# A change to a kernel

A Trainium2 kernel in Tile for eight cores. Each change is traced through the code before it is run; then its result is given, and at the end why.

## The reference

~~~python
import numpy as np
import jax
import jax.numpy as jnp
def _softmax(x, axis=-1):
    return jax.nn.softmax(x, axis=axis)
def _gelu(x):
    return jax.nn.gelu(x, approximate=True)
def _silu(x):
    return jax.nn.silu(x)
def _sigmoid(x):
    return jax.nn.sigmoid(x)
def _layernorm(x, axis=-1, eps=1e-5):
    m = jnp.mean(x, axis=axis, keepdims=True)
    v = jnp.var(x, axis=axis, keepdims=True)
    return (x - m) / jnp.sqrt(v + eps)
def _scatter_add(tgt, idx, src, axis=0):
    return tgt.at[idx].add(src)
def _segment_sum(src, seg, n):
    return jax.ops.segment_sum(src, seg, n)
kernel_name = 'mk_conv_preact_d1_conv_nhwc64_9be2af'
def setup_float32(seed: int = 0):
    np.random.seed(seed)
    _w = jnp.asarray
    def _rec_inputs():
        import jax
        import jax.numpy as jnp
        _gk = jax.random.key(0)
        x = -0.0001246 + 0.9999 * jax.random.normal(jax.random.fold_in(_gk, 1), (8192, 9, 9, 64), jnp.float32)
        return x
    x = _rec_inputs()
    def _L0_conv_setup():
        import jax, jax.numpy as jnp
        import numpy as np
        WS, STRIDE, GRID, HW = (3, 2, 4, 9)
        HEADS, HEAD_DIM, DIM = (4, 16, 64)
        INNER = HEADS * HEAD_DIM
        BATCH = 8192
        _RI = (np.arange(GRID) * STRIDE)[:, None] + np.arange(WS)[None, :]
        _coords = np.array([[x, y] for x in range(WS) for y in range(WS)])
        _REL = _coords[None, :, :] - _coords[:, None, :] + (WS - 1)
        key = jax.random.key(0)
        ks = jax.random.split(key, 6)
        return {'x': jax.random.normal(ks[0], (BATCH, HW, HW, DIM), jnp.float32), 'w_qkv': jax.random.normal(ks[1], (3 * INNER, DIM), jnp.float32) * 0.05, 'pos_embedding': jax.random.normal(ks[2], (2 * WS - 1, 2 * WS - 1), jnp.float32), 'w1': jax.random.normal(ks[3], (DIM // 2, INNER), jnp.float32) * 0.05, 'b1': jnp.zeros((DIM // 2,), jnp.float32), 'ln_g': jnp.ones((DIM // 2,), jnp.float32), 'ln_b': jnp.zeros((DIM // 2,), jnp.float32), 'w2': jax.random.normal(ks[4], (DIM, DIM // 2), jnp.float32) * 0.05, 'b2': jnp.zeros((DIM,), jnp.float32)}
    _L0_conv_all = _L0_conv_setup()
    _L0_conv_in = {k: v for k, v in _L0_conv_all.items() if k in ('w_qkv', 'pos_embedding', 'w1', 'b1', 'ln_g', 'ln_b', 'w2', 'b2', )}
    del _L0_conv_all
    return {
        "x": x,
        "L0_conv_w_qkv": _L0_conv_in["w_qkv"],
        "L0_conv_pos_embedding": _L0_conv_in["pos_embedding"],
        "L0_conv_w1": _L0_conv_in["w1"],
        "L0_conv_b1": _L0_conv_in["b1"],
        "L0_conv_ln_g": _L0_conv_in["ln_g"],
        "L0_conv_ln_b": _L0_conv_in["ln_b"],
        "L0_conv_w2": _L0_conv_in["w2"],
        "L0_conv_b2": _L0_conv_in["b2"],
    }
def reference_float32(x, L0_conv_w_qkv, L0_conv_pos_embedding, L0_conv_w1, L0_conv_b1, L0_conv_ln_g, L0_conv_ln_b, L0_conv_w2, L0_conv_b2):
    import jax
    import jax.numpy as jnp
    def _L0_conv_ref(x, w_qkv, pos_embedding, w1, b1, ln_g, ln_b, w2, b2):
        import jax, jax.numpy as jnp
        import numpy as np
        WS, STRIDE, GRID, HW = (3, 2, 4, 9)
        HEADS, HEAD_DIM, DIM = (4, 16, 64)
        INNER = HEADS * HEAD_DIM
        BATCH = 8192
        _RI = (np.arange(GRID) * STRIDE)[:, None] + np.arange(WS)[None, :]
        _coords = np.array([[x, y] for x in range(WS) for y in range(WS)])
        _REL = _coords[None, :, :] - _coords[:, None, :] + (WS - 1)
        b = x.shape[0]
        ri = jnp.asarray(_RI)
        rel0 = jnp.asarray(_REL[..., 0])
        rel1 = jnp.asarray(_REL[..., 1])
        qkv = jnp.einsum('bhwc,oc->bhwo', x, w_qkv)
        win = qkv[:, ri[:, None, :, None], ri[None, :, None, :], :]
        win = win.reshape(b, GRID * GRID, WS * WS, 3 * INNER)
        q, k, v = jnp.split(win, 3, axis=-1)
        def to_heads(t):
            return t.reshape(b, GRID * GRID, WS * WS, HEADS, HEAD_DIM).transpose(0, 3, 1, 2, 4)
        q, k, v = (to_heads(q), to_heads(k), to_heads(v))
        bias = pos_embedding[rel0, rel1]
        attn = jnp.einsum('bhwid,bhwjd->bhwij', q, k) * HEAD_DIM ** (-0.5) + bias
        attn = jax.nn.softmax(attn, axis=-1)
        out = jnp.einsum('bhwij,bhwjd->bhwid', attn, v)
        outf = out.transpose(0, 3, 1, 4, 2).reshape(b, WS * WS * INNER, GRID * GRID)
        tmp = outf.reshape(b, INNER, WS, WS, GRID, GRID).transpose(0, 4, 5, 2, 3, 1)
        canvas = jnp.zeros((b, HW, HW, INNER), out.dtype)
        canvas = canvas.at[:, ri[:, None, :, None], ri[None, :, None, :], :].add(tmp)
        h1 = jnp.einsum('bhwc,oc->bhwo', canvas, w1) + b1
        mu = jnp.mean(h1, -1, keepdims=True)
        var = jnp.var(h1, -1, keepdims=True)
        h1 = (h1 - mu) * jax.lax.rsqrt(var + 1e-05) * ln_g + ln_b
        h1 = jax.nn.gelu(h1, approximate=False)
        return jnp.einsum('bhwc,oc->bhwo', h1, w2) + b2
    def _gn(v, G=32, eps=1e-5):
        B_, H_, W_, C_ = v.shape
        g = v.reshape(B_, H_, W_, G, C_ // G)
        m = jnp.mean(g, axis=(1, 2, 4), keepdims=True)
        s = jnp.var(g, axis=(1, 2, 4), keepdims=True)
        return ((g - m) / jnp.sqrt(s + eps)).reshape(v.shape)
    def _ln_c(v, eps=1e-6):
        m = jnp.mean(v, axis=-1, keepdims=True)
        s = jnp.var(v, axis=-1, keepdims=True)
        return (v - m) / jnp.sqrt(s + eps)
    def _ln_t(v, eps=1e-5):
        m = jnp.mean(v, axis=-1, keepdims=True)
        s = jnp.var(v, axis=-1, keepdims=True)
        return (v - m) / jnp.sqrt(s + eps)
    def _to_tokens(v):
        B_, H_, W_, C_ = v.shape
        return v.reshape(B_, H_ * W_, C_)
    def _from_tokens(t, like):
        return t.reshape(like.shape)
    x = x + _L0_conv_ref(_gn(x), L0_conv_w_qkv, L0_conv_pos_embedding, L0_conv_w1, L0_conv_b1, L0_conv_ln_g, L0_conv_ln_b, L0_conv_w2, L0_conv_b2)
    return x
_drawn_inputs = setup_float32
def setup_float32(seed=0):
    import zlib
    import numpy as np
    out = dict(_drawn_inputs(seed))
    spreads = {'L0_conv_b1': (0.0, 0.1),
     'L0_conv_ln_g': (1.0, 0.2),
     'L0_conv_ln_b': (0.0, 0.442),
     'L0_conv_b2': (0.0, 0.1)}
    factors = {}
    for name, (base, spread) in spreads.items():
        noise = np.random.default_rng([zlib.crc32(name.encode()), seed]).standard_normal(out[name].shape)
        drawn = base * np.exp(spread * noise) if base else spread * noise
        out[name] = jnp.asarray(drawn.astype(out[name].dtype))
    for name, factor in factors.items():
        out[name] = (out[name] * factor).astype(out[name].dtype)
    return out
def setup_inputs():
    return {k: jnp.asarray(v).astype(jnp.bfloat16) for k, v in setup_float32(0).items()}
def reference(**inputs):
    out = reference_float32(**{k: v.astype(jnp.float32) for k, v in inputs.items()})
    return jax.tree.map(lambda v: v.astype(jnp.bfloat16), out)
~~~

## The kernel

This version passes the check below. Lines that stand in the diff are not repeated here, as marked.

~~~python
import numpy as np
import concourse.bass as bass
from concourse import mybir
from concourse.libnrt import PhysicalAddress
from concourse.replica_groups import get_dma_mask_from_physical, logical_to_physical_core_id
BF = mybir.dt.bfloat16
F32 = mybir.dt.float32
ACT = mybir.ActivationFunctionType
ALU = mybir.AluOpType
AX = mybir.AxisListType
NCORE = 8
T = 128
NT = 8
BLK = 32
SAFE_LO = 2.0 ** -40
SAFE_HI = 2.0 ** 60
BIAS_MAX = 40.0
def input_shard_spec():
    return {}
def _consts():
    c = {}
    c["ident"] = np.eye(128, dtype=np.float32)
    p = np.arange(128)
    sec, ch = p // 64, p % 64
    same = (ch[:, None] // 2 == ch[None, :] // 2).astype(np.float32)
    c["gsum0"] = same * (sec[:, None] == 0)
    c["gsum1"] = same
    blk = (p[:, None] // 32 == p[None, :] // 32).astype(np.float32)
    c["mean32"] = blk / 32.0
    c["cent32"] = np.eye(128, dtype=np.float32) - blk / 32.0
    z = np.zeros((108, 16, 64), np.float32)
    for m in range(16):
        for h in range(4):
            z[27 * h:27 * h + 27, m, 16 * h + m] = 1.0
    c["zden"] = z.reshape(108, 1024)
    oh = np.zeros((25, 36, 27), np.float32)
    mk = np.zeros((27, 36), np.float32)
    for gx in range(4):
        for r in range(3):
            for s in range(3):
                col = gx * 9 + r * 3 + s
                for rj in range(3):
                    for sj in range(3):
                        j = rj * 9 + 2 * gx + sj
                        oh[(rj - r + 2) * 5 + (sj - s + 2), col, j] = 1.0
                        mk[j, col] = 1.0
    c["oneh"] = oh.reshape(25, 972)
    c["wmask"] = mk
    w = np.zeros((128, 9, 2, 2, 2, 2), np.float32)
    for q in range(128):
        hd = q % 64
        for i in range(9):
            rs = (64 * i + hd) % 9
            r, s = rs // 3, rs % 3
            for dr in range(2):
                for ds in range(2):
                    yp, xp = r - 2 * dr, s - 2 * ds
                    if yp in (0, 1) and xp in (0, 1) and not (dr == 0 and r == 2) and not (ds == 0 and s == 2):
                        w[q, i, dr, ds, yp, xp] = 1.0
    c["w1mask"] = w.reshape(128, 144)
    return c
class K:
    pass
def _setup(tc, nc, ins, k, pool, spool, pp, dpool):
    cn = _consts()
    def const(name):
        a = cn[name]
        d = nc.inline_tensor(a, name="cst_" + name)
        t = pool.tile(list(a.shape), BF, name="c_" + name)
        nc.gpsimd.dma_start(out=t[:], in_=d[:, :])
        return t
    k.ident = const("ident")
    k.gsum0 = const("gsum0")
    k.gsum1 = const("gsum1")
    k.mean32 = const("mean32")
    cent = const("cent32")
    k.zden = const("zden")
    oneh = const("oneh")
    wmask = const("wmask")
    w1mask = const("w1mask")
    wq, w1, w2 = ins["L0_conv_w_qkv"], ins["L0_conv_w1"], ins["L0_conv_w2"]
    wqs = pool.tile([64, 3, 64], BF, name="wqs")
# ... lines 83 to 89 stand in the diff
        nc.vector.memset(wb[:], 0.0)
        nc.vector.tensor_copy(out=wb[0:64, 0:64], in_=pt[0:64, 0, 0:64])
        nc.vector.tensor_copy(out=wb[64:128, 64:128], in_=pt[64:128, 0, 0:64])
# ... lines 93 to 99 stand in the diff
    dr = dpool.tile([576, 32], BF, name="w1rep")
    nc.sync.dma_start(out=dr[:, :].rearrange("(c r) o -> c r o", r=9), in_=w1r[:])
    gt = pool.tile([128, 9, 32], BF, name="w1gat")
    for hf in range(2):
        nc.sync.dma_start(out=gt[64 * hf:64 * hf + 64], in_=dr[:, :].rearrange("(i p) o -> p i o", p=64))
    k.w4 = pool.tile([128, 9, 16, 32], BF, name="w4")
    for i in range(9):
        nc.vector.tensor_tensor(
            out=k.w4[:, i], in0=gt[:, i:i + 1, :].to_broadcast([128, 16, 32]),
            in1=w1mask[:, 16 * i:16 * i + 16, None].to_broadcast([128, 16, 32]), op=ALU.mult)
    w2s = pool.tile([64, 32], BF, name="w2s")
# ... lines 111 to 117 stand in the diff
        nc.vector.tensor_copy(out=k.w2bd[32 * cl:32 * cl + 32, 64 * cl:64 * cl + 64], in_=pt2[32 * cl:32 * cl + 32, 0, 0:64])
    vb = pool.tile([128, 3], BF, name="vb")
# ... lines 120 to 126 stand in the diff
    nc.vector.tensor_copy(out=k.vec[:, 1:3], in_=vb[:, 1:3])
    nc.vector.memset(k.vec[:, 3:4], 1e-5)
    k.b1c, k.lng, k.lnb, k.eps = (k.vec[:, j:j + 1] for j in range(4))
    k.b2 = pool.tile([128, 64], BF, name="b2")
# ... lines 131 to 137 stand in the diff
    k.biasv = pool.tile([27, 36], F32, name="biasv")
    nc.vector.tensor_copy(out=k.biasv[:], in_=pe[0:27, 0, 0:36])
    ef = pool.tile([27, 36], F32, name="ef")
    nc.scalar.activation(out=ef[:], in_=k.biasv[:], func=ACT.Exp)
    k.expb = pool.tile([108, 36], BF, name="expb")
    eb = pool.tile([27, 36], BF, name="eb")
    nc.vector.tensor_tensor(out=eb[:], in0=ef[:], in1=wmask[:], op=ALU.mult)
    for h in range(4):
        nc.sync.dma_start(out=k.expb[27 * h:27 * h + 27], in_=eb[:])
    k.safe = pool.tile([128, 144], F32, name="safe")
    nc.gpsimd.memset(k.safe[:], 1.0)
    k.kbd = []
    k.vbd = []
    k.xt = []
    for j in range(2):
        kb = pool.tile([128, 216 * 32 + 640], BF, name=f"kbd{j}")
        nc.gpsimd.memset(kb[:].bitcast(mybir.dt.uint32), 0)
        k.kbd.append(kb)
        vb_ = pool.tile([108, 2, 2, 4, 2, 64, 4], BF, name=f"vbd{j}")
        nc.vector.memset(vb_[:].rearrange("p a b c d e f -> p (a b c d e f)").bitcast(mybir.dt.uint32), 0)
        k.vbd.append(vb_)
        x_ = pool.tile([128, 64, T], BF, name=f"xt{j}")
        nc.gpsimd.memset(x_[:, 45:64].rearrange("p a b -> p (a b)").bitcast(mybir.dt.uint32), 0)
# ... lines 161 to 262 stand in the diff
                for gyy in range(2):
# ... lines 264 to 412 stand in the diff
    phys = logical_to_physical_core_id(arm.logical - rank, arm.node_id_4)
    pa = PhysicalAddress.from_phys(phys, node_id=arm.node_id_4)
    return rank, pa, get_dma_mask_from_physical(arm.pa.phys, phys)
def _mask_of(arm, rank):
    src = logical_to_physical_core_id(arm.logical - arm.logical % NCORE + rank, arm.node_id_4)
    dst = logical_to_physical_core_id(arm.logical - arm.logical % NCORE, arm.node_id_4)
    return get_dma_mask_from_physical(src, dst)
def _exchange(tc, nc, cc, j, obuf, recv, outf, last):
    for arm in tc.SwitchCoreId([mybir.EngineType.Pool]):
        rank, pa, mask = _chip_root(arm)
        if rank:
            if True:
                a, e = CHUNKS[j]
                cc.remote_dma(recv[j][rank - 1], obuf[j][:], remote_sem=cc.sems[j], pid=pa.pnc,
                              routing_id=pa.rid, dma_engine_mask=mask)
        else:
            if j == 0:
                cc.wait_entry_barrier(synchronizes=[recv[0][:]])
            for c in ([j - 1] if j else []) + ([j] if last else []):
                a, e = CHUNKS[c]
                inc = sum(bin(_mask_of(arm, r)).count("1") for r in range(1, NCORE))
                cc.wait_inc(cc.sems[c], inc, acquire=[recv[c][:]])
                for r in range(1, NCORE):
                    nc.gpsimd.dma_start(out=outf[r * NT * T + a * T:r * NT * T + e * T, :], in_=recv[c][r - 1])
def kernel(tc, ins, outs):
    from contextlib import ExitStack
    nc = tc.nc
    pid = nc.sync.partition_id()
    k = K()
    with ExitStack() as es, nc.allow_low_precision(reason="bf16 storage"):
        _pools(tc, es, k)
        x2 = ins["x"][:, :, :, :].rearrange("b h w c -> b (h w c)")
        outf = outs[0][:, :, :, :].rearrange("b h w c -> b (h w c)")
        pdr = es.enter_context(tc.tile_pool(name="pdr", bufs=1, space=bass.MemoryType.DRAM))
# ... lines 447 to 453 stand in the diff
            j = [c for c, (a, e) in enumerate(CHUNKS) if a <= t < e][0]
            a, e = CHUNKS[j]
            nc.sync.dma_start(out=outf[t * T:t * T + T, :], in_=xt[:])
# ... lines 457 to 470 stand in the diff
~~~

## The check

Each version is built for the chip and then run in the instruction-level simulator with its race detector on. The run must end, and the outputs must be finite and agree with the reference within bounds. A version can fail by a data race, a semaphore race, a deadlock, NaN or inf, wrong values, a read of memory that it has not written, or a refusal by the build. The simulator fills memory that was never written with NaN and refuses most reads of bytes that still belong to an earlier tile. Tile gives a tile its slot at its first write; tiles of one tag take their slots in the order in which the code first writes them, while other ready work may be reordered; a deadlock over slots is found when the kernel is built.

## Change 1, to the kernel above

~~~diff
--- before.py
+++ after.py
@@ -83,7 +83,7 @@
     nc.sync.dma_start(out=wqs[:], in_=wq[:, :].rearrange("(t o) c -> o t c", t=3))
     k.wbd = []
     for t in range(3):
-        pt = pp.tile([128, 2, 1024], BF, name="ptw", tag="g")
+        pt = pp.tile([128, 2, 1024], BF, name="ptw", tag="h")
         nc.tensor.transpose(pt[0:64, 0, 0:64], wqs[:, t, :], k.ident[0:64, 0:64])
         nc.tensor.transpose(pt[64:128, 0, 0:64], wqs[:, t, :], k.ident[0:64, 0:64])
         wb = pool.tile([128, 128], BF, name=f"wbd{t}")
@@ -93,7 +93,7 @@
         k.wbd.append(wb)
     w1s = pool.tile([32, 64], BF, name="w1s")
     nc.sync.dma_start(out=w1s[:], in_=w1[:, :])
-    pw = pp.tile([128, 2, 512], F32, name="pw1", tag="g")
+    pw = pp.tile([128, 2, 512], F32, name="pw1", tag="h")
     nc.tensor.matmul(pw[0:64, 0, 0:32], lhsT=w1s[:], rhs=cent[0:32, 0:32], start=True, stop=True)
     w1r = pool.tile([64, 9, 32], BF, name="w1r")
     nc.vector.tensor_copy(out=w1r[:], in_=pw[0:64, 0:1, 0:32].to_broadcast([64, 9, 32]))
@@ -111,7 +111,7 @@
     nc.sync.dma_start(out=w2s[:], in_=w2[:, :])
     k.w2bd = pool.tile([128, 256], BF, name="w2bd")
     nc.vector.memset(k.w2bd[:], 0.0)
-    pt2 = pp.tile([128, 2, 1024], BF, name="ptw2", tag="g")
+    pt2 = pp.tile([128, 2, 1024], BF, name="ptw2", tag="h")
     for cl in range(4):
         nc.tensor.transpose(pt2[32 * cl:32 * cl + 32, 0, 0:64], w2s[:], k.ident[0:64, 0:64])
     for cl in range(4):
@@ -120,7 +120,7 @@
     for j, nm in enumerate(("L0_conv_b1", "L0_conv_ln_g", "L0_conv_ln_b")):
         for cl in range(4):
             nc.scalar.dma_start(out=vb[32 * cl:32 * cl + 32, j:j + 1], in_=ins[nm][:].unsqueeze(1))
-    pb = pp.tile([128, 2, 512], F32, name="pb", tag="g")
+    pb = pp.tile([128, 2, 512], F32, name="pb", tag="h")
     nc.tensor.matmul(pb[:, 0, 0:1], lhsT=cent[:], rhs=vb[:, 0:1], start=True, stop=True)
     k.vec = pool.tile([128, 4], F32, name="vec")
     nc.vector.tensor_copy(out=k.vec[:, 0:1], in_=pb[:, 0, 0:1])
@@ -131,7 +131,7 @@
     nc.sync.dma_start(out=k.b2[:], in_=ins["L0_conv_b2"][:].unsqueeze(0).to_broadcast([128, 64]))
     pos = pool.tile([25, 1], BF, name="pos")
     nc.sync.dma_start(out=pos[:], in_=ins["L0_conv_pos_embedding"][:, :].rearrange("a b -> (a b)").unsqueeze(1))
-    pe = pp.tile([128, 2, 512], F32, name="pe", tag="g")
+    pe = pp.tile([128, 2, 512], F32, name="pe", tag="h")
     for col in range(36):
         nc.tensor.matmul(pe[0:27, 0, col:col + 1], lhsT=oneh[:, 27 * col:27 * col + 27],
                          rhs=pos[:], start=True, stop=True)
@@ -161,102 +161,140 @@
         k.xt.append(x_)
     nc.scalar.preload_act_table_set("natural_log_exp_and_others")
     k.blkno = 0
-def _front(nc, k, t, xsrc):
-    st = K()
-    st.x = k.px.tile([T, 5184], BF, name="x")
-    nc.sync.dma_start(out=st.x[:], in_=xsrc)
-    xt = k.xt[t % 2]
-    st.xn = xt
-    xv = st.x[:].rearrange("p (a c) -> p a c", c=64)
-    for c0 in range(0, 45, 16):
-        n = min(16, 45 - c0)
-        pt = k.pg.tile([128, 2, 1024], BF, name="pt", tag="g")
+class _Tile:
+    def __init__(self, tc, nc, k, t, xsrc):
+        self.tc, self.nc, self.k, self.t, self.xsrc = tc, nc, k, t, xsrc
+        self.xt = k.xt[t % 2]
+    def load(self):
+        self.x = self.k.px.tile([T, 5184], BF, name="x", tag="x")
+        self.nc.sync.dma_start(out=self.x[:], in_=self.xsrc)
+    def transpose(self, u):
+        nc, k = self.nc, self.k
+        c0 = 8 * u
+        n = min(8, 45 - c0)
+        xv = self.x[:].rearrange("p (a c) -> p a c", c=64)
+        pt = k.pg.tile([128, 1024], BF, name="pt", tag="g")
         for j in range(n):
-            q = c0 + j
             for s in range(2):
-                nc.tensor.transpose(pt[64 * s:64 * s + 64, j // 8, (j % 8) * 128:(j % 8) * 128 + 128], xv[:, q + 36 * s, :], k.ident[:])
-        nc.vector.tensor_copy(out=xt[:, c0:c0 + n, :], in_=pt[:].rearrange("p a b -> p (a b)")[:, 0:n * 128].rearrange("p (a b) -> p a b", b=128))
-    yield st
-    ps = k.pg.tile([128, 2, 512], F32, name="pstat", tag="g")
-    for q in range(45):
-        nc.tensor.matmul(ps[:, 0, 0:T], lhsT=(k.gsum0 if q < 9 else k.gsum1)[:], rhs=xt[:, q, :], start=(q == 0), stop=(q == 44))
-    m = k.psm.tile([128, T], BF, name="m")
-    nc.scalar.activation(out=m[:], in_=ps[:, 0, 0:T], func=ACT.Copy, scale=1.0 / 162.0)
-    for c0 in range(0, 45, 9):
-        nc.vector.tensor_tensor(out=xt[:, c0:c0 + 9], in0=xt[:, c0:c0 + 9], in1=m[:, None, :].to_broadcast([128, 9, T]), op=ALU.subtract)
-        sq = k.psm.tile([128, 9, T], BF, name="sq")
-        nc.gpsimd.tensor_tensor(out=sq[:], in0=xt[:, c0:c0 + 9], in1=xt[:, c0:c0 + 9], op=ALU.mult)
-        for j in range(9):
-            q = c0 + j
-            nc.tensor.matmul(ps[:, 1, 0:T], lhsT=(k.gsum0 if q < 9 else k.gsum1)[:], rhs=sq[:, j, :], start=(q == 0), stop=(q == 44))
-    yield st
-    lv = k.psm.tile([128, T], F32, name="lv")
-    nc.scalar.activation(out=lv[:], in_=ps[:, 1, 0:T], func=ACT.Ln, scale=1.0 / 162.0, bias=k.eps)
-    rs = k.psm.tile([128, T], BF, name="rs")
-    nc.scalar.activation(out=rs[:], in_=lv[:], func=ACT.Exp, scale=-0.5)
-    for c0 in range(0, 45, 15):
-        nc.vector.tensor_tensor(out=xt[:, c0:c0 + 15], in0=xt[:, c0:c0 + 15], in1=rs[:, None, :].to_broadcast([128, 15, T]), op=ALU.mult)
-    nc.gpsimd.tensor_tensor(out=xv, in0=xv, in1=k.b2[:, None, :].to_broadcast([128, 81, 64]), op=ALU.add)
-    st.g = k.pgl.tile([128, T, 25], BF, name="g")
-    yield st
-def _qk(nc, k, st, b):
-    bk = K()
-    bk.q = k.pq.tile([128, 45, 32], BF, name="q")
-    kk = k.pk.tile([128, 45, 32], BF, name="k")
-    bk.kbd = k.kbd[k.blkno % 2]
-    bk.vbd = k.vbd[k.blkno % 2]
-    k.blkno += 1
-    xb = st.xn[:, 0:45].rearrange("p q (m b n) -> p q m b n", m=2, b=4)[:, :, :, b]
-    def mm(pt, bank, which, c0):
-        nc.tensor.matmul(pt[:, bank, 0:480].rearrange("p (q m n) -> p q m n", m=2, n=16), lhsT=k.wbd[which][:],
-                         rhs=xb[:, c0:c0 + 15], start=True, stop=True)
-    pq = k.pg.tile([128, 2, 512], F32, name="pq", tag="g")
-    mm(pq, 0, 0, 0)
-    mm(pq, 1, 0, 15)
-    nc.scalar.activation(out=bk.q[:, 0:30].rearrange("p (a q) i -> p a (q i)", a=2), in_=pq[:, :, 0:480], func=ACT.Copy)
-    pk = k.pg.tile([128, 2, 512], F32, name="pk", tag="g")
-    mm(pk, 0, 1, 0)
-    mm(pk, 1, 1, 15)
-    nc.vector.tensor_copy(out=kk[:, 0:30].rearrange("p (a q) i -> p a (q i)", a=2), in_=pk[:, :, 0:480])
-    pr = k.pg.tile([128, 2, 512], F32, name="pr", tag="g")
-    mm(pr, 0, 1, 30)
-    mm(pr, 1, 0, 30)
-    nc.vector.tensor_copy(out=kk[:, 30:45].rearrange("p q i -> p (q i)"), in_=pr[:, 0, 0:480])
-    nc.scalar.activation(out=bk.q[:, 30:45].rearrange("p q i -> p (q i)"), in_=pr[:, 1, 0:480], func=ACT.Copy)
-    kd = bk.kbd[:, 0:216 * 32].rearrange("p (g h f) -> p g h f", g=2, h=4)
-    kf = kk[:].rearrange("p q i -> p (q i)")
-    for h in range(4):
-        for s in range(2):
-            p0 = 64 * s + 16 * h
-            src = kf[p0:p0 + 16, 0:864]
-            src = bass.AP(tensor=src.tensor, offset=src.offset, ap=[list(src.ap[0]), [576, 2], [1, 864]])
-            nc.sync.dma_start(out=kd[p0:p0 + 16, :, h], in_=src)
-    return bk
-def _v(nc, k, st, bk, b):
-    vs = k.pv.tile([90, 4, 2, 64, 4], BF, name="vs")
-    xp = st.xn[:].rearrange("p q (m i) -> p (q m) i", m=2)
-    for n0 in range(0, 16, 8):
-        pt = k.pg.tile([128, 2, 512], F32, name="pv", tag="g")
-        for n in range(8):
-            nc.tensor.matmul(pt[:, n // 4].rearrange("p (s c f) -> p s c f", s=2, c=4)[:, :, n % 4],
-                             lhsT=xp[:, :, 16 * b + n0 + n], rhs=k.wbd[2][:], start=True, stop=True)
-        a0 = n0 // 4
-        nc.vector.tensor_copy(
-            out=vs[:, a0:a0 + 2].rearrange("p a s f c -> p (a s) c f"),
-            in_=pt[0:90].rearrange("p a (s c f) -> p (a s) c f", s=2, c=4))
-    for gyy in range(2):
+                nc.tensor.transpose(pt[64 * s:64 * s + 64, j * 128:j * 128 + 128], xv[:, c0 + j + 36 * s, :], k.ident[:])
+        nc.vector.tensor_copy(out=self.xt[:, c0:c0 + n, :], in_=pt[:, 0:n * 128].rearrange("p (a b) -> p a b", b=128))
+    def _stat(self, src):
+        nc, k = self.nc, self.k
+        ps = k.ph.tile([128, 2, 512], F32, name="pstat", tag="h")
+        for q in range(45):
+            nc.tensor.matmul(ps[:, 0, 0:T], lhsT=(k.gsum0 if q < 9 else k.gsum1)[:], rhs=src(q), start=(q == 0), stop=(q == 44))
+        return ps
+    def mean(self):
+        ps = self._stat(lambda q: self.xt[:, q, :])
+        self.m = self.k.psm.tile([128, T], BF, name="m")
+        self.nc.scalar.activation(out=self.m[:], in_=ps[:, 0, 0:T], func=ACT.Copy, scale=1.0 / 162.0)
+    def centre(self, u):
+        nc, k = self.nc, self.k
+        c0 = 9 * u
+        xs = self.xt[:, c0:c0 + 9]
+        nc.vector.tensor_tensor(out=xs, in0=xs, in1=self.m[:, None, :].to_broadcast([128, 9, T]), op=ALU.subtract)
+        if u < 4:
+            dst = self.x[:, 1152 * u:1152 * u + 1152].rearrange("p (q i) -> p q i", i=T)
+        else:
+            self.sq = k.psq.tile([128, 9, T], BF, name="sq")
+            dst = self.sq[:]
+        nc.gpsimd.tensor_tensor(out=dst, in0=xs, in1=xs, op=ALU.mult)
+    def var(self):
+        nc, k = self.nc, self.k
+        ps = self._stat(lambda q: self.x[:, 128 * q:128 * q + 128] if q < 36 else self.sq[:, q - 36])
+        lv = k.psm.tile([128, T], F32, name="lv")
+        nc.scalar.activation(out=lv[:], in_=ps[:, 0, 0:T], func=ACT.Ln, scale=1.0 / 162.0, bias=k.eps)
+        self.rs = k.psm.tile([128, T], BF, name="rs")
+        nc.scalar.activation(out=self.rs[:], in_=lv[:], func=ACT.Exp, scale=-0.5)
+    def norm(self, u):
+        xs = self.xt[:, 15 * u:15 * u + 15]
+        self.nc.vector.tensor_tensor(out=xs, in0=xs, in1=self.rs[:, None, :].to_broadcast([128, 15, T]), op=ALU.mult)
+    def reload(self):
+        self.r = self.k.px.tile([T, 5184], BF, name="xr", tag="x")
+        self.nc.sync.dma_start(out=self.r[:], in_=self.xsrc)
+    def bias2(self, u):
+        xv = self.r[:].rearrange("p (a c) -> p a c", c=64)[:, 27 * u:27 * u + 27]
+        self.nc.gpsimd.tensor_tensor(out=xv, in0=xv, in1=self.k.b2[:, None, :].to_broadcast([128, 27, 64]), op=ALU.add)
+    def gelu(self):
+        nc, k = self.nc, self.k
+        gf = self.g[:].rearrange("p a b -> p (a b)")
+        nc.scalar.activation(out=gf, in_=gf, func=ACT.Gelu, scale=k.lng, bias=k.lnb)
+        nc.scalar.preload_act_table_set("natural_log_exp_and_others")
+    def out(self, u):
+        nc, k = self.nc, self.k
+        xv = self.r[:].rearrange("p (y x c) -> p y x c", x=9, c=64)
+        pt = k.pg.tile([128, 512], F32, name="pw2", tag="g")
+        if u < 10:
+            ey, e0 = u // 2, 2 * (u % 2)
+            for j in range(2):
+                nc.tensor.matmul(pt[:, 256 * j:256 * j + 256], lhsT=self.g[:, :, 5 * ey + e0 + j], rhs=k.w2bd[:], start=True, stop=True)
+            ny = 2 if ey < 4 else 1
+            dst = xv[:, 2 * ey:2 * ey + ny, 2 * e0:2 * e0 + 4].rearrange("p y (a b) c -> p y a (b c)", b=2)
+            src = pt[:].rearrange("p (a y f) -> p y a f", a=2, y=2)[:, 0:ny]
+            nc.vector.tensor_tensor(out=dst, in0=src, in1=dst, op=ALU.add)
+        else:
+            w2 = k.w2bd[:].rearrange("p (y x c) -> p y x c", y=2, x=2)[:, :, 0, :]
+            if u == 10:
+                for ey in range(4):
+                    nc.tensor.matmul(pt[:, 128 * ey:128 * ey + 128].rearrange("p (a b) -> p a b", b=64),
+                                     lhsT=self.g[:, :, 5 * ey + 4], rhs=w2, start=True, stop=True)
+                dst, src = xv[:, 0:8, 8, :], pt[:].rearrange("p (a b) -> p a b", b=64)
+            else:
+                nc.tensor.matmul(pt[:, 0:64], lhsT=self.g[:, :, 24], rhs=w2[:, 0], start=True, stop=True)
+                dst, src = xv[:, 8, 8, :], pt[:, 0:64]
+            nc.vector.tensor_tensor(out=dst, in0=src, in1=dst, op=ALU.add)
+SG = (3, 3, 3, 3, 2, 2)
+class _Block:
+    def __init__(self, nc, k, tl, B):
+        self.nc, self.k, self.tl, self.b = nc, k, tl, B % 4
+        self.kbd, self.vbd = k.kbd[B % 2], k.vbd[B % 2]
+    def qk(self, u):
+        nc, k = self.nc, self.k
+        c0 = 15 * (u // 2)
+        if u == 0:
+            self.q = k.pq.tile([128, 45, 32], BF, name="q")
+            self.kk = k.pk.tile([128, 45, 32], BF, name="k")
+        xb = self.tl.xt[:, c0:c0 + 15].rearrange("p q (m b n) -> p q m b n", m=2, b=4)[:, :, :, self.b]
+        which = 1 - u % 2
+        pt = k.pg.tile([128, 512], F32, name="pqk", tag="g")
+        nc.tensor.matmul(pt[:, 0:480].rearrange("p (q m n) -> p q m n", m=2, n=16), lhsT=k.wbd[which][:], rhs=xb, start=True, stop=True)
+        if which:
+            nc.vector.tensor_copy(out=self.kk[:, c0:c0 + 15].rearrange("p q i -> p (q i)"), in_=pt[:, 0:480])
+        else:
+            nc.scalar.activation(out=self.q[:, c0:c0 + 15].rearrange("p q i -> p (q i)"), in_=pt[:, 0:480], func=ACT.Copy)
+    def kdiag(self):
+        kd = self.kbd[:, 0:216 * 32].rearrange("p (g h f) -> p g h f", g=2, h=4)
+        kf = self.kk[:].rearrange("p q i -> p (q i)")
         for h in range(4):
-            for im in range(2):
-                s0 = 36 * gyy + im
-                nc.sync.dma_start(
-                    out=bk.vbd[27 * h:27 * h + 27, im, gyy].rearrange("p a s f c -> p (a s) (f c)")[:, :, 64 * h:64 * h + 64],
-                    in_=vs[s0:s0 + 53:2].rearrange("p a s f c -> p (a s) (f c)")[:, :, 64 * h:64 * h + 64])
-def _scores(nc, k, bk, b):
-    kbd = bk.kbd
-    bk.p = k.pp_.tile([108, 16, 2, 144], BF, name="p")
-    qv = bk.q[:].rearrange("p (y x) i -> p y x i", x=9)
-    for n0 in range(0, 16, 3):
-        nn = min(3, 16 - n0)
+            for s in range(2):
+                p0 = 64 * s + 16 * h
+                src = kf[p0:p0 + 16, 0:864]
+                src = bass.AP(tensor=src.tensor, offset=src.offset, ap=[list(src.ap[0]), [576, 2], [1, 864]])
+                self.nc.sync.dma_start(out=kd[p0:p0 + 16, :, h], in_=src)
+    def v(self, u):
+        nc, k = self.nc, self.k
+        if u == 0:
+            self.vs = k.pv.tile([90, 4, 2, 64, 4], BF, name="vs")
+        xp = self.tl.xt[:].rearrange("p q (m i) -> p (q m) i", m=2)
+        pt = k.pg.tile([128, 512], F32, name="pv", tag="g")
+        pv = pt[:].rearrange("p (s c f) -> p s c f", s=2, c=4)
+        for c in range(4):
+            nc.tensor.matmul(pv[:, :, c], lhsT=xp[:, :, 16 * self.b + 4 * u + c], rhs=k.wbd[2][:], start=True, stop=True)
+        nc.scalar.activation(out=self.vs[:, u].rearrange("p s f c -> p s c f"), in_=pv[0:90], func=ACT.Copy)
+    def vdiag(self):
+        for gyy in range(2):
+            for h in range(4):
+                for im in range(2):
+                    s0 = 36 * gyy + im
+                    self.nc.sync.dma_start(
+                        out=self.vbd[27 * h:27 * h + 27, im, gyy].rearrange("p a s f c -> p (a s) (f c)")[:, :, 64 * h:64 * h + 64],
+                        in_=self.vs[s0:s0 + 53:2].rearrange("p a s f c -> p (a s) (f c)")[:, :, 64 * h:64 * h + 64])
+    def score(self, u):
+        nc, k = self.nc, self.k
+        if u == 0:
+            self.p = k.pp_.tile([108, 16, 2, 144], BF, name="p")
+        n0, nn = sum(SG[:u]), SG[u]
+        qv = self.q[:].rearrange("p (y x) i -> p y x i", x=9)
         sp = k.ps.tile([128, 2, 512], F32, name="s", tag="s")
         for n in range(nn):
             for im in range(2):
@@ -264,149 +302,193 @@
                     for s in range(2):
                         img = 16 * im + n0 + n
                         co = ((n * 2 + im) * 2 + gyy) * 36
-                        y0 = 2 * gyy
-                        base = qv[64 * s:64 * s + 64, y0:y0 + 3, :, img]
+                        base = qv[64 * s:64 * s + 64, 2 * gyy:2 * gyy + 3, :, img]
                         ap = [list(z) for z in base.ap]
                         rows, cols = ap[1], ap[2]
                         mvap = bass.AP(tensor=base.tensor, offset=base.offset,
                                        ap=[ap[0], [cols[0] * 2, 4], [rows[0], 3], [cols[0], 3]])
                         k0 = gyy * 108 * 32 + img
-                        nc.tensor.matmul(sp[:, s, co:co + 36], lhsT=kbd[64 * s:64 * s + 64, k0:k0 + 127 * 32 + 1:32],
+                        nc.tensor.matmul(sp[:, s, co:co + 36], lhsT=self.kbd[64 * s:64 * s + 64, k0:k0 + 127 * 32 + 1:32],
                                          rhs=mvap, start=True, stop=True)
-        pv = bk.p[:, n0:n0 + nn].rearrange("p n m (s f) -> p s (n m) f", s=2)
+        pv = self.p[:, n0:n0 + nn].rearrange("p n m (s f) -> p s (n m) f", s=2)
         nc.scalar.activation(out=pv, in_=sp[0:108, :, 0:nn * 144].rearrange("p s (a f) -> p s a f", f=72), func=ACT.Exp, scale=0.25)
-        fl = bk.p[:, n0:n0 + nn].rearrange("p n m (u f) -> p (n m u) f", f=36)
+        fl = self.p[:, n0:n0 + nn].rearrange("p n m (u f) -> p (n m u) f", f=36)
         nc.vector.tensor_tensor(out=fl, in0=fl, in1=k.expb[:, None, :].to_broadcast([108, nn * 8, 36]), op=ALU.mult)
-    pd = k.pg.tile([128, 2, 512], F32, name="pden", tag="g")
-    for n in range(16):
-        for im in range(2):
-            nc.tensor.matmul(pd[64 * im:64 * im + 64, 0, 0:144], lhsT=k.zden[:, 64 * n:64 * n + 64], rhs=bk.p[:, n, im, :],
-                             start=(n == 0), stop=(n == 15))
-    den = k.psm.tile([128, 144], F32, name="den")
-    nc.scalar.activation(out=den[:], in_=pd[:, 0, 0:144], func=ACT.Ln)
-    rec = k.psm.tile([128, 144], BF, name="rec")
-    nc.scalar.activation(out=rec[:], in_=den[:], func=ACT.Exp, scale=-1.0)
-    sd = k.pd.tile([8, 16 * 144], BF, name="recd")
-    nc.sync.dma_start(out=sd[:].rearrange("c (n f) -> (c n) f", f=144), in_=rec[:])
-    bk.rb = k.prb.tile([128, 16, 144], BF, name="rb")
-    nc.sync.dma_start(out=bk.rb[:].rearrange("p n f -> p (n f)"), in_=sd[:].unsqueeze(1).to_broadcast([8, 16, 2304]))
-def _mix(nc, k, st, bk, b):
-    o = k.po.tile([128, 16, 144], BF, name="o")
-    for n0 in range(0, 16, 6):
-        nn = min(6, 16 - n0)
-        pn = k.pg.tile([128, 2, 512], F32, name="pn", tag="g")
-        for n in range(nn):
+    def den(self):
+        nc, k = self.nc, self.k
+        pd = k.pg.tile([128, 512], F32, name="pden", tag="g")
+        for n in range(16):
+            for im in range(2):
+                nc.tensor.matmul(pd[64 * im:64 * im + 64, 0:144], lhsT=k.zden[:, 64 * n:64 * n + 64], rhs=self.p[:, n, im, :],
+                                 start=(n == 0), stop=(n == 15))
+        lden = k.psm.tile([128, 144], F32, name="lden")
+        nc.scalar.activation(out=lden[:], in_=pd[:, 0:144], func=ACT.Ln)
+        rec = k.psm.tile([128, 144], BF, name="rec")
+        nc.scalar.activation(out=rec[:], in_=lden[:], func=ACT.Exp, scale=-1.0)
+        self.sd = k.pd.tile([8, 16 * 144], BF, name="recd")
+        nc.sync.dma_start(out=self.sd[:].rearrange("c (n f) -> (c n) f", f=144), in_=rec[:])
+    def spread(self):
+        k = self.k
+        self.rb = k.prb.tile([128, 16, 144], BF, name="rb")
+        self.nc.sync.dma_start(out=self.rb[:].rearrange("p n f -> p (n f)"), in_=self.sd[:].unsqueeze(1).to_broadcast([8, 16, 2304]))
+    def av(self, u):
+        nc, k = self.nc, self.k
+        if u == 0:
+            self.o = k.po.tile([128, 16, 144], BF, name="o")
+        n0, nn = sum(SG[:u]), SG[u]
+        pn = k.pg.tile([128, 512], F32, name="pn", tag="g")
+        for n in range(n0, n0 + nn):
             for gy in range(4):
                 for im in range(2):
-                    co = (n % 3) * 144 + gy * 36
-                    nc.tensor.matmul(pn[64 * im:64 * im + 64, n // 3, co:co + 36],
-                                     lhsT=bk.vbd[:, im, gy % 2, (n0 + n) // 4, gy // 2, :, (n0 + n) % 4],
-                                     rhs=bk.p[:, n0 + n, im, 36 * gy:36 * gy + 36], start=True, stop=True)
-        if nn == 6:
-            nc.vector.tensor_tensor(out=o[:, n0:n0 + 6].rearrange("p (a n) f -> p a (n f)", a=2), in0=pn[:, :, 0:432],
-                                    in1=bk.rb[:, n0:n0 + 6].rearrange("p (a n) f -> p a (n f)", a=2), op=ALU.mult)
-        else:
-            for a in range((nn + 2) // 3):
-                w = min(3, nn - 3 * a)
-                nc.vector.tensor_tensor(out=o[:, n0 + 3 * a:n0 + 3 * a + w].rearrange("p n f -> p (n f)"), in0=pn[:, a, 0:144 * w],
-                                        in1=bk.rb[:, n0 + 3 * a:n0 + 3 * a + w].rearrange("p n f -> p (n f)"), op=ALU.mult)
-    ov = o[:].rearrange("p n (y x i) -> p n y x i", y=4, x=4)
-    hp = k.pg.tile([128, 2, 512], F32, name="hp", tag="g")
-    for i in range(9):
-        for dr in range(2):
-            for ds in range(2):
-                for im in range(2):
-                    hv = hp[:, im, 0:400].rearrange("p (n y x) -> p n y x", y=5, x=5)
-                    nc.tensor.matmul(hv[:, :, dr:dr + 4, ds:ds + 4],
-                                     lhsT=k.w4[64 * im:64 * im + 64, i, 8 * dr + 4 * ds:8 * dr + 4 * ds + 4, :],
-                                     rhs=ov[64 * im:64 * im + 64, :, :, :, i],
-                                     start=(i == 0 and dr == 0 and ds == 0), stop=(i == 8 and dr == 1 and ds == 1),
-                                     skip_group_check=True)
-    hs = k.pln.tile([128, 2, 400], BF, name="hs")
-    nc.scalar.activation(out=hs[:], in_=hp[:, :, 0:400], func=ACT.Square, bias=k.b1c)
-    hc = k.pln.tile([128, 2, 400], BF, name="hc")
-    nc.vector.tensor_scalar(out=hc[:], in0=hp[:, :, 0:400], scalar1=k.b1c, scalar2=None, op0=ALU.add)
-    pv = k.pg.tile([128, 2, 512], F32, name="pvar", tag="g")
-    for im in range(2):
-        nc.tensor.matmul(pv[:, im, 0:400], lhsT=k.mean32[:], rhs=hs[:, im], start=True, stop=True)
-    nc.scalar.activation(out=pv[:, :, 0:400], in_=pv[:, :, 0:400], func=ACT.Ln, bias=k.eps)
-    rs = k.pln.tile([128, 2, 400], BF, name="hrs")
-    nc.scalar.activation(out=rs[:], in_=pv[:, :, 0:400], func=ACT.Exp, scale=-0.5)
-    gv = st.g[:].rearrange("p (m b n) e -> p m b (n e)", m=2, b=4)[:, :, b]
-    nc.gpsimd.tensor_tensor(out=gv, in0=hc[:], in1=rs[:], op=ALU.mult)
-def _tail(tc, nc, k, st):
-    gf = st.g[:].rearrange("p a b -> p (a b)")
-    ge = nc.scalar.activation(out=gf, in_=gf, func=ACT.Gelu, scale=k.lng, bias=k.lnb)
-    with tc.issue_after(ge.ins if hasattr(ge, "ins") else ge):
-        nc.scalar.preload_act_table_set("natural_log_exp_and_others")
-    xv = st.x[:].rearrange("p (y x c) -> p y x c", x=9, c=64)
-    for ey in range(5):
-        pt = k.pg.tile([128, 2, 512], F32, name="pw2", tag="g")
-        pf = pt[:].rearrange("p a b -> p (a b)")
-        for ex in range(4):
-            nc.tensor.matmul(pf[:, 256 * ex:256 * ex + 256], lhsT=st.g[:, :, 5 * ey + ex], rhs=k.w2bd[:], start=True, stop=True)
-        pe = pf.rearrange("p (x y f) -> p x y f", y=2, f=128)
-        for yp in range(2):
-            y = 2 * ey + yp
-            if y > 8:
-                continue
-            dst = xv[:, y, 0:8].rearrange("p (a b) c -> p a (b c)", b=2)
-            nc.vector.tensor_tensor(out=dst, in0=pe[:, :, yp], in1=dst, op=ALU.add)
-    pt = k.pg.tile([128, 2, 512], F32, name="pw2", tag="g")
-    for ey in range(5):
-        nc.tensor.matmul(pt[:].rearrange("p a b -> p (a b)")[:, 128 * ey:128 * ey + (128 if ey < 4 else 64)].rearrange("p (a b) -> p a b", b=64),
-                         lhsT=st.g[:, :, 5 * ey + 4], rhs=k.w2bd[:].rearrange("p (y x c) -> p y x c", y=2, x=2)[:, 0:(2 if ey < 4 else 1), 0, :], start=True, stop=True)
-    nd = pt[:].rearrange("p a b -> p (a b)")
-    dst = xv[:, 0:8, 8, :]
-    nc.vector.tensor_tensor(out=dst, in0=nd[:, 0:512].rearrange("p (a b) -> p a b", b=64), in1=dst, op=ALU.add)
-    nc.vector.tensor_tensor(out=xv[:, 8, 8, :], in0=nd[:, 512:576], in1=xv[:, 8, 8, :], op=ALU.add)
+                    co = (n - n0) * 144 + gy * 36
+                    nc.tensor.matmul(pn[64 * im:64 * im + 64, co:co + 36],
+                                     lhsT=self.vbd[:, im, gy % 2, n // 4, gy // 2, :, n % 4],
+                                     rhs=self.p[:, n, im, 36 * gy:36 * gy + 36], start=True, stop=True)
+        nc.vector.tensor_tensor(out=self.o[:, n0:n0 + nn].rearrange("p n f -> p (n f)"), in0=pn[:, 0:144 * nn],
+                                in1=self.rb[:, n0:n0 + nn].rearrange("p n f -> p (n f)"), op=ALU.mult)
+    def fold(self, i0, i1):
+        nc, k = self.nc, self.k
+        if i0 == 0:
+            self.hp = k.ph.tile([128, 2, 512], F32, name="hp", tag="h")
+        ov = self.o[:].rearrange("p n (y x i) -> p n y x i", y=4, x=4)
+        for i in range(i0, i1):
+            for dr in range(2):
+                for ds in range(2):
+                    w = 128 if i == 0 or dr == 0 else (64 if ds == 0 else 32)
+                    for im in range(2):
+                        hv = self.hp[0:w, im, 0:400].rearrange("p (n y x) -> p n y x", y=5, x=5)
+                        c = 8 * dr + 4 * ds
+                        nc.tensor.matmul(hv[:, :, dr:dr + 4, ds:ds + 4],
+                                         lhsT=k.w4[64 * im:64 * im + 64, i, c:c + w // 32, :],
+                                         rhs=ov[64 * im:64 * im + 64, :, :, :, i],
+                                         start=(i == 0 and dr == 0 and ds == 0), stop=(i == 8 and dr == 1 and ds == 1),
+                                         skip_group_check=True)
+    def square(self):
+        nc, k = self.nc, self.k
+        self.hs = k.pln.tile([128, 2, 400], BF, name="hs")
+        nc.scalar.activation(out=self.hs[:], in_=self.hp[:, :, 0:400], func=ACT.Square, bias=k.b1c)
+        self.hc = k.pln.tile([128, 2, 400], BF, name="hc")
+        nc.vector.tensor_scalar(out=self.hc[:], in0=self.hp[:, :, 0:400], scalar1=k.b1c, scalar2=None, op0=ALU.add)
+    def norm(self):
+        nc, k = self.nc, self.k
+        for im in range(2):
+            nc.tensor.matmul(self.hp[:, im, 0:400], lhsT=k.mean32[:], rhs=self.hs[:, im], start=True, stop=True)
+        nc.scalar.activation(out=self.hp[:, :, 0:400], in_=self.hp[:, :, 0:400], func=ACT.Ln, bias=k.eps)
+        rs = k.pln.tile([128, 2, 400], BF, name="hrs")
+        nc.scalar.activation(out=rs[:], in_=self.hp[:, :, 0:400], func=ACT.Exp, scale=-0.5)
+        if self.b == 0:
+            self.tl.g = k.pgl.tile([128, T, 25], BF, name="g")
+        gv = self.tl.g[:].rearrange("p (m b n) e -> p m b (n e)", m=2, b=4)[:, :, self.b]
+        nc.gpsimd.tensor_tensor(out=gv, in0=self.hc[:], in1=rs[:], op=ALU.mult)
 def _pools(tc, es, k):
     def sb(name, bufs):
         return es.enter_context(tc.sbuf_pool(name=name, bufs=bufs))
     k.pc = sb("pc", 1)
     k.px = sb("px", 2)
-    k.pxt = None
     k.pq = sb("pq", 2)
-    k.pk = sb("pk", 2)
+    k.pk = sb("pk", 1)
     k.pv = sb("pv", 1)
     k.pp_ = sb("pp", 2)
-    k.prb = sb("prb", 2)
+    k.prb = sb("prb", 1)
     k.po = sb("po", 1)
     k.pgl = sb("pgl", 1)
     k.pln = sb("pln", 1)
+    k.psq = sb("psq", 1)
     k.psm = sb("psm", 2)
     k.ps = es.enter_context(tc.psum_pool(name="ps", bufs=2))
+    k.ph = es.enter_context(tc.psum_pool(name="ph", bufs=1))
     k.pg = es.enter_context(tc.psum_pool(name="pg", bufs=2))
-    k.pd = es.enter_context(tc.tile_pool(name="pd", bufs=4, space=bass.MemoryType.DRAM))
+    k.pd = es.enter_context(tc.tile_pool(name="pd", bufs=2, space=bass.MemoryType.DRAM))
 def main_loop(tc, nc, k, xsrc, emit, nt):
-    sts = {}
-    def front(t):
-        for s in _front(nc, k, t, xsrc(t)):
-            sts[t] = s
-            yield
-    for _ in front(0):
-        pass
+    tl = [_Tile(tc, nc, k, t, xsrc(t)) for t in range(nt)]
     nb = 4 * nt
-    bks = {0: _qk(nc, k, sts[0], 0)}
-    fr = iter(())
-    for B in range(nb + 1):
+    bl = [_Block(nc, k, tl[B // 4], B) for B in range(nb)]
+    f = tl[0]
+    f.load()
+    for u in range(6):
+        f.transpose(u)
+    f.mean()
+    for u in range(5):
+        f.centre(u)
+    f.var()
+    for u in range(3):
+        f.norm(u)
+    for u in range(6):
+        bl[0].qk(u)
+    bl[0].kdiag()
+    def step(B):
         t, b = divmod(B, 4)
-        if B < nb:
-            _v(nc, k, sts[t], bks[B], b)
-            if B + 1 < nb:
-                bks[B + 1] = _qk(nc, k, sts[(B + 1) // 4], (B + 1) % 4)
-            _scores(nc, k, bks[B], b)
-        if B:
-            tp, bp = divmod(B - 1, 4)
-            _mix(nc, k, sts[tp], bks[B - 1], bp)
-            if bp == 3:
-                _tail(tc, nc, k, sts[tp])
-                emit(tp, sts[tp].x)
-        if B < nb:
-            if b == 0 and t + 1 < nt:
-                fr = front(t + 1)
-            if b < 3:
-                next(fr, None)
+        cur = bl[B] if B < nb else None
+        nxt = bl[B + 1] if B + 1 < nb else None
+        prv = bl[B - 1] if 0 <= B - 1 < nb else None
+        old = bl[B - 2] if 0 <= B - 2 < nb else None
+        front = tl[t + 1] if t + 1 < nt else None
+        back = tl[t - 1] if t else None
+        for s in range(6):
+            if cur:
+                cur.score(s)
+            if s == 0 and b == 0:
+                if front:
+                    if t == 0:
+                        front.load()
+                    front.transpose(0)
+                if back:
+                    back.reload()
+            if s < 2 and nxt:
+                for u in range(3):
+                    nxt.qk(3 * s + u)
+                if s == 1:
+                    nxt.kdiag()
+            if s == 1 and prv:
+                prv.den()
+            if s in (1, 2) and old:
+                old.fold(5 * (s - 1), 5 + 4 * (s - 1))
+                if s == 2:
+                    old.square()
+            if s in (2, 3) and cur:
+                cur.v(2 * (s - 2))
+                cur.v(2 * (s - 2) + 1)
+                if s == 3:
+                    cur.vdiag()
+            if s == 2 and prv:
+                prv.spread()
+            if s == 3 and old:
+                old.norm()
+            if s >= 3 and prv:
+                prv.av(2 * (s - 3))
+                prv.av(2 * (s - 3) + 1)
+            if b == 0:
+                if front:
+                    if s < 5:
+                        front.transpose(s + 1)
+                    else:
+                        front.mean()
+                if back and s >= 3:
+                    back.bias2(s - 3)
+            if b == 1:
+                if front:
+                    if s < 5:
+                        front.centre(s)
+                    else:
+                        front.var()
+                if back and s == 5:
+                    back.gelu()
+            if b == 2:
+                if back and s < 4:
+                    for u in range(3):
+                        back.out(3 * s + u)
+                if back and s == 4:
+                    emit(t - 1, back.r)
+                if front and s in (1, 2, 3):
+                    front.norm(s - 1)
+            if b == 3 and s == 2 and t + 2 < nt:
+                tl[t + 2].load()
+    for B in range(nb + 2):
+        step(B)
+    tl[nt - 1].gelu()
+    for u in range(12):
+        tl[nt - 1].out(u)
+    emit(nt - 1, tl[nt - 1].r)
 CHUNKS = ((0, 2), (2, 4), (4, 6), (6, 7), (7, 8))
 def _chip_root(arm):
     rank = arm.logical % NCORE
@@ -447,7 +529,7 @@
         obuf = [pdr.tile([(e - a) * T, 5184], BF, name=f"obuf{j}") for j, (a, e) in enumerate(CHUNKS)]
         recv = [pdr.tile([NCORE - 1, (e - a) * T, 5184], BF, name=f"recv{j}") for j, (a, e) in enumerate(CHUNKS)]
         cc = es.enter_context(tc.collective(replica_groups=[list(range(NCORE))], shared_outs=[r[:] for r in recv], sems=len(CHUNKS)))
-        _setup(tc, nc, ins, k, k.pc, None, k.pg, k.pd)
+        _setup(tc, nc, ins, k, k.pc, None, k.ph, k.pd)
         def xsrc(t):
             return x2[bass.ds(pid * (NT * T) + t * T, T), :]
         def emit(t, xt):
@@ -457,14 +539,16 @@
             nc.sync.dma_start(out=obuf[j][(t - a) * T:(t - a) * T + T, :], in_=xt[:])
             if t == e - 1:
                 _exchange(tc, nc, cc, j, obuf, recv, outf, e == NT)
-        main_loop(tc, nc, k, xsrc, emit, NT)
+        with tc.manual_schedule():
+            main_loop(tc, nc, k, xsrc, emit, NT)
 def bench_kernel(tc, ins, outs):
     from contextlib import ExitStack
     nc = tc.nc
     k = K()
     with ExitStack() as es, nc.allow_low_precision(reason="bf16 storage"):
         _pools(tc, es, k)
-        _setup(tc, nc, ins, k, k.pc, None, k.pg, k.pd)
+        _setup(tc, nc, ins, k, k.pc, None, k.ph, k.pd)
         x2 = ins["x"][:, :, :, :].rearrange("b h w c -> b (h w c)")
         outf = outs[0][:, :, :, :].rearrange("b h w c -> b (h w c)")
-        main_loop(tc, nc, k, lambda t: x2[t * T:t * T + T, :], lambda t, xt: nc.sync.dma_start(out=outf[t * T:t * T + T, :], in_=xt[:]), NT)
+        with tc.manual_schedule():
+            main_loop(tc, nc, k, lambda t: x2[t * T:t * T + T, :], lambda t, xt: nc.sync.dma_start(out=outf[t * T:t * T + T, :], in_=xt[:]), NT)
~~~

### Trace

1. The hunks, in the diff's order.
   - `_setup`: five PSUM tiles move from tag `"g"` to tag `"h"`.
   - `_front`, `_tail`: now `_Tile` units. `x` is overwritten with squares and later read from DRAM again as `r` (same tag `"x"`). PSUM tiles of tag `"g"` shrink to one bank; `pstat` takes tag `"h"`.
   - `_qk`, `_v`, `_scores`, `_mix`: now `_Block` units. `fold` writes `hp` with narrowed widths `w`; `norm` reuses `hp` and allocates `g`.
   - `_pools`: `pk` and `prb` drop to 1 buffer, `psq` and `ph` appear, `pd` drops to 2.
   - `main_loop`: a six-slice `step(B)`, followed by a tail. The callers pass `k.ph` and wrap the loop in `tc.manual_schedule()`.

2. PSUM space. `ps` is 2 x 2 banks, `ph` 1 x 2, and `pg` 2 x 1 (`[128, 512]` F32 and `[128, 1024]` BF are 2 KiB each). The sum is 8, and the Trainium skill's PSUM page gives 8 banks per partition. SBUF shrinks: `sq` goes from two buffers to one, `kk` saves 2880 bytes and `rb` saves 4608.

3. Can tag `"h"`, with one slot, jam? Setup tiles are evacuated one after another. In a step, `hp` lives from s=1 to the `Exp` at s=3, and `pstat` only at s=5 of b=0 and b=1. These lifetimes are disjoint.

4. Does the narrowed `fold` lose data? The mask holds `yp = r - 2*dr`. For dr=1 only yp=0 survives, hence 64 rows; with ds=1 only xp=0 survives, hence 32. For dr=0, ds=1, rows of yp=1 remain and `w` is 128. At i=0 all widths are 128, so every quadrant and column is written at least once. The first matmul of each bank clears the bits over four quadrants, and later ones add or overwrite, as the PSUM page states. The ranges are 0..5 and 5..9, which cover nine taps. The values hold.

5. Tag `"x"`, two slots. `x0` ends at the prologue's `var`; `x1` is loaded in step 0 and ends at step 1's `var`; `x2` loads in step 3, `r0` in step 4. At step 4 the live tiles are `x2` and `r0`; `x3` loads in step 7, after `x2` ended at step 5, and `r0` left at step 6. The count never passes two. The squares take 4 x 1152 = 4608 of 5184 columns, and q 36..44 come from `sq`; all are written before `var`.

6. Other reuse. `xt[t%2]` is rewritten in step 4t+4 for tile t+2, while tile t's last `v` is in step 4t+3. `kbd[(B+1)%2]` is rewritten in step B after block B-1 scored in step B-1. `vbd[B%2]` is written at s=3 of step B; block B-2 read it in step B-1. `o` of block B-1 starts at s=3, after the old `o` was folded at s=1 and 2. `rb` is replaced at s=2, after the previous `av` calls. `p` has two slots for two live blocks. Each order closes.

7. Operands. `v` evacuates `[90,2,4,64]` into `[90,2,64,4]` rearranged to the same shape. `out` for u<10 maps `(a y f)` = 2 x 2 x 128 to two rows by two column pairs; ey=4 takes ny=1. Units 10 and 11 cover column 8. `SG` sums to 16, and 3 x 144 = 432 columns fit a bank. No GpSimd operand is in PSUM.

8. `g` has one slot. `old.norm()` at s=3 of step 4t+2, for block 4t, makes tile t's `g`:
   `self.tl.g = k.pgl.tile([128, T, 25], BF, name="g")`
   In that same slice, `back.out(3 * s + u)` reads tile t-1's `g` for units 9, 10, 11, later in the code. Does this close a cycle? The new write is on GpSimd and waits for three units' TensorE matmuls. Those need `"g"` PSUM slots, freed by VectorE adds and the `av` multiplies, which need `rb` and `r`; `r` had its GpSimd `bias2` in step 4t. None waits on the blocked GpSimd instruction. With order kept per engine, there is no cycle. If `manual_schedule` were to allot slots along one global order, the build would stop here; how it allots is not printed. This stays a possible fault.

9. The loop's ends. `for B in range(nb + 2)` with nt=8, nb=32 runs B from 0 to 33. At B=32, t=8, b=0: `back` is `tl[7]`, so `reload` and `bias2` run for tile 7. `old` is block 30. At B=33, t=8, b=1: `old` is block 31, whose `norm` at s=3 fills the last quarter of `tl[7].g`.

10. At B=33, s=5 the line `if back and s == 5:` is reached. `back = tl[t - 1] if t else None` gives `tl[7]`, with no condition on t < nt, so `back.gelu()` runs. For middle tiles, such as t=4 at B=17, this is the sole call for tile 3, and `out` follows in step 18.

11. After the loop comes `tl[nt - 1].gelu()`, again tile 7. `gelu` works in place: `out=gf, in_=gf, func=ACT.Gelu, scale=k.lng, bias=k.lnb`. Does anything refill `g` between the two calls? The last `norm` was at B=33, s=3, before both. So tile 7 gets Gelu(lng * Gelu(lng * h + lnb) + lnb).

12. Size of the error. The normalised h has unit spread; an input of 1 with lng=1, lnb=0 gives 0.84 after one pass and about 0.67 after two, and -1 gives -0.16, then about -0.07. Nonzero `ln_b` shifts it further. `w2` has spread 0.05 over 32 terms, so outputs of that tile move by several hundredths on a residual near 1, in 128 of each core's 1024 rows. The numbers remain finite.

13. Weighing. The double Gelu is certain on every schedule, ends finite and spoils one eighth of the rows. The `g` slot inversion of step 8 would come earlier, at the build, but depends on the allotment. The forecast is wrong values in the last tile of each core, with a slot deadlock as the runner-up.

Verdict before the run: it gives wrong values (chance of passing: 8 in 100).

### Result

The version gave wrong values.

~~~text
AssertionError: relative error 5.021750e-02 > 2e-2
assert 0.0502175003611056 < 0.02
~~~

## Trying a fix

Steps 10 and 11 found this fault: `tl[7]` receives `gelu` at B=33 and again after the loop. The relative error 5.021750e-02 against 2e-2 is finite, as step 12 expects. A repair must leave one in-place call per tile; the loop already gives it.

~~~diff
--- before.py
+++ after.py
@@ -486,5 +486,4 @@
     for B in range(nb + 2):
         step(B)
-    tl[nt - 1].gelu()
     for u in range(12):
         tl[nt - 1].out(u)
~~~

Step 33 still calls `gelu` at s=5, after the last `norm` at s=3, and the twelve `out` units follow, so tile 7 matches the others. No tile, slot or bank is added. The failing run reached the comparison, so the slot question of step 8 did not stop it. The remaining risk is a second value fault: the reported error is somewhat larger than a rough estimate for one tile in eight gives. Chance of passing: 86 in 100.

The patched version passed the check.

The run confirms that one `gelu` per tile brings every output within bounds, so no second value fault of that size remains; the patched version was not run on a chip. The patch cures the fault and gives up neither an overlap nor a part of the change. The other place to mend is `if back and s == 5:`, which could take a test that t is below nt, with the call after the loop kept.

## Why change 1 failed

The rule comes from the code: `gelu` reads and writes the same bytes (`out=gf, in_=gf`), so it must run once per fill of `g`. Before the change `_tail` held the only such call and ran once per tile, under `if bp == 3:`. A chip would be harmed too, since the instruction stream itself asks for the second Gelu; that is not run.

The trace in hindsight. The forecast was right. Steps 10 and 11 decided it: the call at B=33 has no test that t is below nt, and no write of `g` falls between the two calls. The build finished, so the doubt of step 8 about the slot of `g` did not stop it there, and the patched version, with the same order, passed. That step rested on unprinted allotment and was rightly left as possible. Steps 5 and 9 hold as well.

To carry over. When a software-pipelined loop gains drain trips beyond the last tile, run those trips by hand and check that each in-place stage there is not also called again after the loop.
